# A change to a kernel

A Trainium2 kernel in raw Bass. Each change is traced through the code before it is run; then its result is given, and at the end why.

## The inputs

From the reference program:

~~~python
kernel_name = 'mk_gnn_preln_d2_gnn_r8_310ea3'
~~~

The reference program's inputs, by name, type and shape:

~~~text
x: float32 [6250, 64]
src: int32 [206250]
dst: int32 [206250]
L0_gnn_W1: float32 [64, 128]
L0_gnn_b1: float32 [128]
L0_gnn_W2: float32 [128, 128]
L0_gnn_b2: float32 [128]
L0_gnn_W3: float32 [128, 128]
L0_gnn_b3: float32 [128]
L0_gnn_W4: float32 [128, 64]
L0_gnn_b4: float32 [64]
L1_gnn_WM1: float32 [64, 128]
L1_gnn_bM1: float32 [128]
L1_gnn_WM2: float32 [128, 128]
L1_gnn_bM2: float32 [128]
L1_gnn_WM3: float32 [128, 64]
L1_gnn_bM3: float32 [64]
L1_gnn_WU1: float32 [128, 128]
L1_gnn_bU1: float32 [128]
L1_gnn_WU2: float32 [128, 128]
L1_gnn_bU2: float32 [128]
L1_gnn_WU3: float32 [128, 64]
L1_gnn_bU3: float32 [64]
~~~

## The kernel

This version passes the check below. Parts that the changes do not touch are left out, as marked.

~~~python
import numpy as np
import concourse.bass as bass
from concourse import mybir
from contextlib import ExitStack, contextmanager
FP32 = mybir.dt.float32
BF16 = mybir.dt.bfloat16
I32 = mybir.dt.int32
I16 = mybir.dt.int16
FP32R = mybir.dt.float32r
FP16 = mybir.dt.float16
U16 = mybir.dt.uint16
U8 = mybir.dt.uint8
FP8 = mybir.dt.float8e4
ALU = mybir.AluOpType
ACT = mybir.ActivationFunctionType
AX = mybir.AxisListType
P = 128
N = 6250
E = 206250
F = 64
H = 128
NW = -(-N // P)
NCH = -(-E // P)
EP = (NCH + 1) * P
NPIV = -(-NCH // P)
FAR = 64 * P
RUN = 64
NU = -(-NW // 2)
NA = NW + NW % 2
FX = F + 1
FT = F + 2
FXP = 3 * FT + 2
TAG = 8192
SMALLEST = 2.0 ** -9
FP16_OF_BF16_ONE = 1.875
GROUP = 32
GROUPS = P // GROUP
HOT_RING = 5
CNT_RING = 3
SHORT = 3
TURNS = [(0, 3), (3, 5), (5, 7)]
LAST_TURNS = [(0, 2), (2, 3), (3, 4)]
KEY_RING = 4
A_RING = 2
BYTE_RING = 2
STEP = 4
SPANS = [(0, 2)] + [(w, min(w + STEP, NW)) for w in range(2, NW, STEP)]
PIECE = 7
PIECES = NW // PIECE
BLOCK_AT = [*range(0, NW - 4, 4), NW - 2, NW]
BLOCKS = len(BLOCK_AT) - 1
FIRST_PAIR = [lo // 2 for lo, hi in SPANS]
assert 4 * 512 <= NW * (P - FX) and NW <= 49 and 2 * P * NU < FAR and NW % PIECE == 0 and NW % 4 == 1 and NW % 2
class Phase:
    def __init__(self, nc, tag, sems):
        self.nc, self.tag, self.ctx, self.sems = nc, tag, ExitStack(), sems
    def sb(self, name, shape, dt=FP32):
        return self.ctx.enter_context(self.nc.sbuf_tensor(f"{self.tag}_{name}", shape, dt))
    def ps(self, name, shape, dt=FP32):
        return self.ctx.enter_context(self.nc.psum_tensor(f"{self.tag}_{name}", shape, dt))
    def sem(self, name):
        return self.sems.enter_context(self.nc.semaphore(f"{self.tag}_{name}"))
    def __enter__(self):
        return self
    def __exit__(self, *error):
        return self.ctx.__exit__(*error)
def group_of(u):
    return max(g for g, first in enumerate(FIRST_PAIR) if first <= u)
def steps(u):
    return 8 if u == 0 else 4 if u == NU - 1 else 7
def base(u):
    return sum(steps(v) for v in range(u))
def nodes_of(u, k):
    if u == 0:
        return range(16 * k, 16 * k + 16)
    if u == NU - 1:
        return range(20 * k, min(20 * k + 20, P // 2))
    return range(20 * k - 12 * (k > SHORT), 20 * k + 20 - 12 * (k >= SHORT))
def counted_with(s):
# ... lines 80 to 88 stand in the diff
        h64 = sums[:, :, 0:F]
        xin = xres[:, :, :]
        parts_pad = sb("parts_pad", [P, NW, FXP], BF16)
        parts66 = parts_pad[:, :, 0:3 * FT].rearrange("p w (t f) -> p w t f", f=FT)
        parts64 = parts66[:, :, :, 1:F + 1]
        ramp = sb("ramp", [P, P])
        part = sb("part", [P, 1])
        node128 = sb("node128", [P, NW])
        cut = sb("cut", [P, 1])
        node = sb("node", [P, NW])
        node_half = sb("node_half", [P, NW])
        grid_lo = sb("grid_lo", [P, P], BF16)
        grid_a = sb("grid_a", [P, NA], BF16)
        ones = sb("ones", [P, P])
        tri = sb("tri", [P, P])
        ident_b = sb("ident_b", [P, P], BF16)
        minus_b = sb("minus_b", [P, P], BF16)
        small_b = sb("small_b", [P, P], BF16)
        piv = sb("piv", [P, NPIV], I16)
        piv_bits = sb("piv_bits", [P, 2, NPIV], I16)
        piv_key = sb("piv_key", [P, 2, NPIV])
        piv_lo = sb("piv_lo", [P, NPIV, P], BF16)
        piv_hi = sb("piv_hi", [P, NPIV, NW], BF16)
        hist = sb("hist", [P, NW])
        hist_sum = sb("hist_sum", [P, NW])
        ones_w = sb("ones_w", [P, NW])
        row_f = sb("row_f", [P, NW])
        row128 = sb("row128", [P, NW])
        row_i = sb("row_i", [P, NW], I32)
        rows = sb("rows", [P, NW, P], I16)
        below = piv_lo[:, 0:STEP, :]
        below_n = sb("below_n", [P, NW])
        start_i = sb("start_i", [P, NW], I32)
        tag_parts = sb("tag_parts", [P, 2, NW])
        key_bytes = sb("key_bytes", [P, BYTE_RING, 4, 2 * RUN], BF16)
        keys_t = sb("keys_t", [P, KEY_RING, 2, P, 2], BF16)
        pairs = [sb(f"cnts{i}", [P, 2, NW, P // 2], U16) for i in range(A_RING)]
        cnts = [t[:, :, :, :].bitcast(FP8) for t in pairs]
        stats = sb("stats", [P, 5, NW])
        eps = sb("eps", [P, 1])
        hot_lo = [sb(f"hot_lo{i}", [P, GROUP, P], BF16) for i in range(HOT_RING)]
        hot_a = [sb(f"hot_a{i}", [P, P, NA], FP16) for i in range(2)]
        tmp = pairs[A_RING - 1][:, :, :, :].rearrange("p t w f -> p (t w f)").bitcast(FP32).rearrange("p (w f) -> p w f", f=F)
        ps_cnt = [ph.ps(f"ps_cnt{i}", [P, 2, 512]) for i in range(CNT_RING)]
        ps_out = [ph.ps(f"ps_out{i}", [P, 2, 256]) for i in range(2)]
        ps_key = [bank[:, 0, 512 - 2 * P:512].rearrange("p (k n) -> p k n", k=2) for bank in ps_cnt]
        first_keys = [ps_key[2], ps_key[0], ps_cnt[0][:, 1, 512 - 2 * P:512].rearrange("p (k n) -> p k n", k=2)]
        ps_hist, ps_row = ps_out[1][:, 0, 0:NW], ps_out[1][:, 0, 64:64 + NW]
        consts = ph.sem("constants_ready")
        tags = ph.sem("tag_columns")
        links = ph.sem("vector_steps")
        piv_in = ph.sem("pivots_loaded")
        x_in = ph.sem("x_loaded")
        piv_hot = ph.sem("pivot_one_hots")
        hist_out = ph.sem("histogram_out")
        hist_ready = ph.sem("histogram_ready")
        ranked = ph.sem("pivots_ranked")
        rows_known = ph.sem("rows_known")
        rows_in = [ph.sem(f"rows_in{i}") for i in range(2)]
        compared = ph.sem("rows_compared")
        halves_ready = ph.sem("halves_ready")
        starts_known = ph.sem("starts_known")
        edges_in = [ph.sem(f"edges_in{g}") for g in range(len(SPANS))]
        keyed = ph.sem("keyed")
        keys_copied = ph.sem("keys_copied")
        hot_ready = ph.sem("hot_ready")
        first_turned = ph.sem("first_keys_turned")
        counted = ph.sem("counted")
        copied = ph.sem("counts_copied")
        summed_out = ph.sem("window_summed")
        totalled = ph.sem("totalled")
        stored = [ph.sem(f"stored{i}") for i in range(A_RING)]
        summed, averaged, centred, squared, squares_summed, rooted, inverted, normalized = (
            ph.sem("norm_" + n) for n in ("summed", "averaged", "centred", "squared", "squares_summed", "rooted",
                                          "inverted", "normalized"))
        part0, rest, part1, rest2, part2 = (ph.sem(n) for n in ("part0", "rest", "part1", "rest2", "part2"))
        shares = [slice(NW * i // 4, NW * (i + 1) // 4) for i in range(4)]
        def wide(row, w):
            return stats[:, row, w, None].broadcast_to([P, w.stop - w.start, F])
        def both(u):
            return min(2, NW - 2 * u)
        sevenths = [slice(q * PIECE, (q + 1) * PIECE) for q in range(PIECES)]
        def left_over(q):
            return ps_out[q % 2][:, :, :].rearrange("p t f -> p (t f)")[:, 0:PIECE * F].rearrange("p (w f) -> p w f", f=F)
        with nc.Block() as block:
            @block.sync
            def _(sp):
# ... lines 176 to 178 left out
                for u in range(NU):
                    sp.wait_ge(copied, base(u + 1))
                    for i in range(PIECES):
                        sp.dma_start(dram["counts"][i, :, 2 * u:2 * u + both(u), :],
                                     pairs[u % A_RING][:, 0:both(u), i * PIECE:(i + 1) * PIECE, :].bitcast(U8).rearrange("p w c d -> p w (c d)")
                                     ).then_inc(stored[u % A_RING], 16)
                for i in range(A_RING):
                    sp.wait_ge(stored[i], 16 * PIECES * len(range(i, NU, A_RING)))
# ... lines 187 to 199 left out
                nc.gpsimd.iota(tag_parts[:, 1, :], [[P, NW]], TAG, 0, **kw).then_inc(tags, 1)
                nc.gpsimd.memset(parts66[:, :, 2, 0:FT:F + 1], 0.0).then_inc(tags, 1)
                def gather_rows(g, lo, hi):
                    for w in range(lo, hi):
                        nc.gpsimd.indirect_dma_start(rows[:, w, :], None, a["dst_rows"],
                                                     bass.IndirectOffsetOnAxis(ap=row_i[:, w:w + 1], axis=0)
                                                     ).then_inc(rows_in[g % 2], 16)
                def gather_edges(g, lo, hi):
                    pool.wait_ge(starts_known, g + 1)
                    for w in range(lo, hi):
                        nc.gpsimd.indirect_dma_start(edges[:, w, :, :].rearrange("p e k -> p (e k)"), None, a["edges"],
                                                     bass.IndirectOffsetOnAxis(ap=start_i[:, w:w + 1], axis=0)
                                                     ).then_inc(edges_in[g], 16)
                pool.wait_ge(rows_known, 1)
                gather_rows(0, *SPANS[0])
                gather_rows(1, SPANS[1][0], SPANS[1][1] - 1)
                gather_edges(0, *SPANS[0])
                gather_rows(1, SPANS[1][1] - 1, SPANS[1][1])
                gather_rows(2, *SPANS[2])
                gather_edges(1, *SPANS[1])
                gather_rows(3, *SPANS[3])
                pool.wait_ge(tags, 3)
                for t in range(2):
                    nc.gpsimd.tensor_scalar(parts66[:, :, t, 0:FT:F + 1], tag_parts[:, t, :, None].broadcast_to([P, NW, 2]), 1 / SMALLEST,
                                            None, ALU.mult).then_inc(tags, 1)
                for g in range(2, len(SPANS)):
                    gather_edges(g, *SPANS[g])
                    if g + 2 < len(SPANS):
                        gather_rows(g + 2, *SPANS[g + 2])
            @block.vector
            def _(dve):
                v = nc.vector
                done = [0]
                def link(ins):
                    done[0] += 1
                    ins.then_inc(links, 1)
                    dve.wait_ge(links, done[0])
                def find_pivots():
                    dve.wait_ge(consts, 3)
                    v.tensor_scalar(tri[:, :], ramp[:, :], part[:, 0:1], None, ALU.is_gt)
                    v.tensor_scalar(ident_b[:, :], ramp[:, :], part[:, 0:1], None, ALU.is_equal)
                    v.tensor_scalar(minus_b[:, :], ramp[:, :], part[:, 0:1], -1.0, ALU.is_equal, ALU.mult)
                    v.tensor_scalar(small_b[:, :], ramp[:, :], part[:, 0:1], SMALLEST, ALU.is_equal, ALU.mult)
                    dve.wait_ge(piv_in, 16)
                    v.tensor_scalar(piv_bits[:, 0, :], piv[:, :], 127, None, ALU.bitwise_and)
                    link(v.tensor_scalar(piv_bits[:, 1, :], piv[:, :], 7, None, ALU.logical_shift_right))
                    link(v.tensor_copy(piv_key[:, :, :], piv_bits[:, :, :]))
                    v.tensor_tensor(piv_lo[:, :, :], ramp[:, None, :].broadcast_to([P, NPIV, P]),
                                    piv_key[:, 0, :, None].broadcast_to([P, NPIV, P]), ALU.is_equal)
                    v.tensor_tensor(piv_hi[:, :, :], ramp[:, None, 0:NW].broadcast_to([P, NPIV, NW]),
                                    piv_key[:, 1, :, None].broadcast_to([P, NPIV, NW]), ALU.is_equal).then_inc(piv_hot, 1)
                def sum_pivots():
                    dve.wait_ge(hist_out, 1)
                    link(v.tensor_copy(hist[:, :], ps_hist))
                    dve.wait_ge(consts, 9)
                    v.tensor_scalar(node_half[:, :], node[:, :], -0.5, None, ALU.add).then_inc(halves_ready, 1)
                    link(v.tensor_tensor_scan(hist_sum[:, :], ones_w[:, :], hist[:, :], 0.0, ALU.mult, ALU.add))
                    v.tensor_tensor(hist_sum[:, :], hist_sum[:, :], hist[:, :], ALU.subtract).then_inc(hist_ready, 1)
                def find_rows():
                    dve.wait_ge(ranked, 1)
                    link(v.tensor_scalar(row_f[:, :], ps_row, -1.0, 0.0, ALU.add, ALU.max))
                    v.tensor_scalar(row128[:, :], row_f[:, :], float(P), float(P // 2), ALU.mult, ALU.add)
                    v.tensor_copy(row_i[:, :], row_f[:, :]).then_inc(rows_known, 1)
                def find_starts(g):
                    lo, hi = SPANS[g]
                    dve.wait_ge(compared, hi)
                    v.scalar_tensor_tensor(start_i[:, lo:hi], below_n[:, lo:hi], 0.5, row128[:, lo:hi], ALU.mult, ALU.add).then_inc(starts_known, 1)
                def match(hot, grid, k, width, u, c, n):
                    shape = [P, n, width // 2, 2]
                    return v.tensor_tensor(hot.rearrange("p c (k t) -> p c k t", t=2),
                                           grid[:, :].rearrange("p (k t) -> p k t", t=2)[:, None, :, :].broadcast_to(shape),
                                           keys_t[:, u % KEY_RING, k, c:c + n, None, :].broadcast_to(shape), ALU.is_equal)
                def chunk_hots(u, c, n):
                    if c == 0:
                        dve.wait_ge(keys_copied, u + 1)
                        if u >= 2:
                            dve.wait_ge(counted, base(u - 1))
                    match(hot_a[u % 2][:, c:c + n, :], grid_a, 1, NA, u, c, n)
                def lane_hots(u, q):
                    s = u * GROUPS + q
# ... lines 280 to 290 stand in the diff
                def norm_mean(q):
                    dve.wait_ge(summed, q + 1)
                    v.tensor_scalar(stats[:, 1, shares[q]], stats[:, 0, shares[q]], 1.0 / F, None, ALU.mult).then_inc(averaged, 1)
                def norm_centre(q):
                    dve.wait_ge(averaged, q + 1)
                    v.tensor_tensor(h64[:, shares[q], :], xin[:, shares[q], :], wide(1, shares[q]),
                                    ALU.subtract).then_inc(centred, 1)
                def norm_squares(q):
                    dve.wait_ge(squared, q + 1)
                    v.tensor_reduce(stats[:, 2, shares[q]], tmp[:, shares[q], :], AX.X, ALU.add).then_inc(squares_summed, 1)
                def norm_invert():
                    dve.wait_ge(rooted, 1)
                    link(v.reciprocal(stats[:, 4, :], stats[:, 3, :]))
                def norm_scale(q):
                    v.scalar_tensor_tensor(h64[:, sevenths[q], :], h64[:, sevenths[q], :], 0.0, wide(4, sevenths[q]), ALU.max,
                                           ALU.mult).then_inc(normalized, 1)
                v.memset(eps[:, :], 1e-5 * SMALLEST ** 2)
                find_pivots()
                sum_pivots()
                find_rows()
                dve.wait_ge(x_in, 16)
                for q in range(4):
                    norm_total(q)
                for q in range(4):
                    norm_mean(q)
                for q in range(4):
                    norm_centre(q)
                    if q == 1:
                        find_starts(0)
                for q in range(4):
                    norm_squares(q)
                chunk_hots(0, 0, GROUP)
                lane_hots(0, 0)
                find_starts(1)
                norm_invert()
                for q in range(PIECES):
                    norm_scale(q)
                chunk_hots(0, GROUP, GROUP)
                lane_hots(0, 1)
                chunk_hots(0, 2 * GROUP, GROUP)
                lane_hots(0, 2)
                find_starts(2)
                chunk_hots(0, 3 * GROUP, GROUP)
                lane_hots(0, 3)
                for u in range(1, NU):
                    last = u == NU - 1
                    if u > 1:
                        chunk_hots(u, 0, P // 2 if last else P)
                    for q in range(GROUPS // 2 if last else GROUPS):
# ... lines 340 to 353 stand in the diff
            def _(act):
                def take_bytes(u):
                    g = group_of(u)
                    to = key_bytes[:, u % BYTE_RING, :, :].rearrange("p k (w e) -> p k w e", e=RUN)
                    source = edges[:, 2 * u:2 * u + both(u), :, :].bitcast(U8).broadcast_to([P, 2, RUN, 4])
                    act.wait_ge(edges_in[g], 16 * (SPANS[g][1] - SPANS[g][0]))
                    nc.scalar.activation(to[:, 0, :, :], source[:, :, :, 0], ACT.Identity, scale=1 / 64)
                    nc.scalar.activation(to[:, 1, :, :], source[:, :, :, 1], ACT.Identity, scale=-4.0)
                    nc.scalar.activation(to[:, 2, :, :], source[:, :, :, 0], ACT.Sign, bias=cut[:, 0:1])
                def take_distances(u):
                    to = key_bytes[:, u % BYTE_RING, 3, :].rearrange("p (w e) -> p w e", e=RUN)
                    for t in range(2):
                        w = min(2 * u + t, NW - 1)
                        last = nc.scalar.activation(to[:, t, :], edges[:, w, :, 1], ACT.Identity, bias=node128[:, w:w + 1],
                                                    scale=float(-P))
                    last.then_inc(keyed, 1)
                def copy_keys(u, b):
                    act.wait_ge(counted, b + 1)
                    if u >= KEY_RING:
                        act.wait_ge(hot_ready, GROUPS * (u - KEY_RING + 1))
                    if u < NU - 1:
                        nc.scalar.activation(keys_t[:, u % KEY_RING, :, :, :], ps_key[b % CNT_RING][:, :, :, None].broadcast_to([P, 2, P, 2]),
                                             ACT.Identity, scale=64.0).then_inc(keys_copied, 1)
                        return
                    for t in range(2):
                        e = slice(t * RUN, (t + 1) * RUN)
                        last = nc.scalar.activation(keys_t[e, u % KEY_RING, :, 0:P // 2, :],
                                                    ps_key[b % CNT_RING][e, :, t * P // 2:(t + 1) * P // 2, None].broadcast_to([RUN, 2, P // 2, 2]),
                                                    ACT.Identity, scale=64.0)
                    last.then_inc(keys_copied, 1)
                def copy_counts(u, k):
                    b = base(u) + k
                    if k == 0 and u >= A_RING:
                        act.wait_ge(stored[u % A_RING], 16 * PIECES * (u // A_RING))
                        act.wait_ge(summed_out, 2 * (u - A_RING) + 2)
                    if k == 0 and u == A_RING - 1:
                        act.wait_ge(squares_summed, 4)
                    act.wait_ge(counted, b + 1)
                    d = nodes_of(u, k)
                    to = pairs[u % A_RING][:, :, :, :]
                    if u == NU - 1:
                        to = to[:, 0, :, :].rearrange("p a (t n) -> p t a n", t=2)
                    nc.scalar.activation(to[:, :, :, d.start // 2:d.stop // 2],
                                         ps_cnt[b % CNT_RING][:, :, 0:len(d) // 2 * NW].rearrange("p t (n a) -> p t a n", a=NW),
                                         ACT.Copy, bias=0.01, scale=256 / FP16_OF_BF16_ONE).then_inc(copied, 1)
                def compare_rows(g, first=0, stop=2 * STEP):
                    lo, hi = SPANS[g]
                    act.wait_ge(rows_in[g % 2], 16 * sum(b - a for a, b in SPANS[g % 2:g + 1:2]))
                    if g:
                        act.wait_ge(compared, lo)
                    for w in range(lo + first, min(lo + stop, hi)):
                        nc.scalar.activation(below[:, w - lo, :], rows[:, w, :], ACT.Sign, bias=node_half[:, w:w + 1], scale=-1.0,
                                             accum_out=below_n[:, w:w + 1]).then_inc(compared, 1)
                def copy_first_keys(u):
                    act.wait_ge(first_turned, u + 1)
                    nc.scalar.activation(keys_t[:, u, :, :, :], first_keys[u][:, :, :, None].broadcast_to([P, 2, P, 2]),
                                         ACT.Identity, scale=64.0).then_inc(keys_copied, 1)
                def copy_first(lo, hi):
                    for k in range(lo, hi):
                        copy_counts(0, k)
                def round0(q):
                    act.wait_ge(normalized, q + 1)
                    nc.scalar.activation(parts64[:, sevenths[q], 0, 0:F], h64[:, sevenths[q], :], ACT.Identity).then_inc(part0, 1)
                def round1(q):
                    act.wait_ge(rest, q + 1)
                    nc.scalar.activation(parts64[:, sevenths[q], 1, 0:F], left_over(q), ACT.Identity).then_inc(part1, 1)
                def round2(q):
                    act.wait_ge(rest2, q + 1)
                    nc.scalar.activation(parts64[:, sevenths[q], 2, 0:F], left_over(q), ACT.Identity).then_inc(part2, 1)
                act.wait_ge(halves_ready, 1)
                nc.scalar.activation(key_bytes[:, 0, 0, 0:1], node_half[:, 0:1], ACT.Sign)
                compare_rows(0)
                for q, w in enumerate(shares):
                    act.wait_ge(centred, q + 1)
                    nc.scalar.activation(tmp[:, w, :], h64[:, w, :], ACT.Square).then_inc(squared, 1)
                act.wait_ge(consts, 9)
                take_bytes(0)
                take_distances(0)
                copy_first_keys(0)
                compare_rows(1)
# ... lines 434 to 439 left out
                round1(0)
                round0(3)
                round1(1)
                round2(0)
                compare_rows(2)
                round2(1)
                round0(4)
                take_bytes(1)
                take_distances(1)
                copy_first(2, 4)
                copy_first_keys(1)
                round1(2)
                round0(5)
                round1(3)
                round2(2)
                round2(3)
                copy_first(4, 6)
                take_bytes(2)
                take_distances(2)
                round0(6)
                round1(4)
                copy_first_keys(2)
                round1(5)
                round2(4)
                compare_rows(3)
                round2(5)
                round1(6)
                round2(6)
                copy_first(6, steps(0))
                for u in range(1, NU):
                    for k in range(steps(u)):
                        if k == SHORT and 0 < u < NU - 2:
                            copy_keys(u + 2, base(u) + k)
                        copy_counts(u, k)
                        if 0 < u < NU - 2 and k == 0:
                            take_bytes(u + 2)
                        if 0 < u < NU - 2 and k == 1:
                            take_distances(u + 2)
                        for g in range(4, len(SPANS)):
                            pair, at = compare_step(g)
                            if u == pair and 0 <= k - at < -(-(SPANS[g][1] - SPANS[g][0]) // 2):
                                compare_rows(g, 2 * (k - at), 2 * (k - at) + 2)
            @block.tensor
            def _(pe):
                def turn_keys(u, to):
                    pe.wait_ge(keyed, u + 1)
                    low, tile, top, away = (key_bytes[:, u % BYTE_RING, i, :] for i in range(4))
                    nc.tensor.matmul(to, top, minus_b[:, None, :].broadcast_to([P, 2, P]), start=True, stop=False)
                    nc.tensor.matmul(to[:, 0, :], low, ident_b[:, :], start=False, stop=False)
                    nc.tensor.matmul(to[:, 1, :], tile, ident_b[:, :], start=False, stop=False)
                    return nc.tensor.matmul(to[:, 1, :], away, ident_b[:, :], start=False, stop=True)
                def count(u, k):
                    b = base(u) + k
                    d = nodes_of(u, k)
                    if b >= CNT_RING:
                        pe.wait_ge(copied, b - CNT_RING + 1)
                    if b in (2, 6):
                        pe.wait_ge(keys_copied, 1 if b == 2 else 3)
                    if k == SHORT and 0 < u < NU - 2:
                        turn_keys(u + 2, ps_key[b % CNT_RING])
                    for odd in range(2):
                        kind = (BF16, FP16)[odd]
                        for j, c in enumerate(d[odd::2]):
                            s = u * GROUPS + c // GROUP
                            if c % GROUP == 0:
                                pe.wait_ge(hot_ready, s + 1)
                            for t in range(2):
                                e = slice(t * RUN, (t + 1) * RUN)
                                last = nc.tensor.matmul(ps_cnt[b % CNT_RING][:, t, j * NW:(j + 1) * NW],
                                                        hot_lo[s % HOT_RING][e, c % GROUP, :].bitcast(kind),
                                                        hot_a[u % 2][e, c, 0:NW].bitcast(kind),
                                                        start=(c == d[0]), stop=(c == d[-1]))
                    last.then_inc(counted, 1)
                def use(u, lo, hi):
                    for t in range(lo, hi):
                        w, c = 2 * u + t // (NW + 1), t % (NW + 1)
                        to = ps_out[u % 2][:, w % 2, 0:3 * FX].rearrange("p (t f) -> p t f", f=FX)
                        with_check = slice(w % 2, w % 2 + FX)
                        if t == 0:
                            pe.wait_ge(copied, base(u + 1))
# ... lines 520 to 526 stand in the diff
                            last = nc.tensor.matmul(to, cnts[u % A_RING][:, w % 2, c, :],
                                                    parts66[:, c, :, with_check], start=(c == 0), stop=False)
                        else:
                            last = nc.tensor.matmul(to, small_b[:, :], parts66[:, w, :, with_check],
                                                    start=False, stop=True)
                        if c == NW:
                            last.then_inc(summed_out, 1)
                pe.wait_ge(piv_hot, 1)
                for j in range(NPIV):
                    last = nc.tensor.matmul(ps_hist, piv_lo[:, j, :], piv_hi[:, j, :], start=(j == 0), stop=(j == NPIV - 1))
                last.then_inc(hist_out, 1)
                pe.wait_ge(hist_ready, 1)
                nc.tensor.matmul(ps_row, tri[:, :], hist[:, :], start=True, stop=False)
                nc.tensor.matmul(ps_row, ones[:, :], hist_sum[:, :], start=False, stop=True).then_inc(ranked, 1)
                pe.wait_ge(consts, 9)
                turn_keys(0, first_keys[0]).then_inc(first_turned, 1)
                def take_first(q):
                    pe.wait_ge(part0, q + 1)
                    if q >= 2:
                        pe.wait_ge(part2, q - 1)
                    nc.tensor.matmul(left_over(q), ident[:, :], h64[:, sevenths[q], :], start=True, stop=False)
                    nc.tensor.matmul(left_over(q), minus_b[:, :], parts64[:, sevenths[q], 0, 0:F], start=False, stop=True).then_inc(rest, 1)
                def take_second(q):
                    pe.wait_ge(part1, q + 1)
                    nc.tensor.matmul(left_over(q), minus_b[:, :], parts64[:, sevenths[q], 1, 0:F], start=False, stop=True,
                                     skip_group_check=True).then_inc(rest2, 1)
                def count_first(lo, hi):
                    for k in range(lo, hi):
                        count(0, k)
                count_first(0, 2)
                take_first(0)
                take_first(1)
                take_second(0)
                take_second(1)
                take_first(2)
                take_first(3)
                count_first(2, 4)
                pe.wait_ge(copied, 4)
                turn_keys(1, first_keys[1]).then_inc(first_turned, 1)
                take_second(2)
                take_second(3)
                count_first(4, 6)
                take_first(4)
                take_first(5)
                turn_keys(2, first_keys[2]).then_inc(first_turned, 1)
                take_second(4)
                take_second(5)
                take_first(6)
                take_second(6)
                count_first(6, steps(0))
                for u in range(1, NU):
                    for i, (lo, hi) in enumerate(TURNS if u < NU - 1 else LAST_TURNS):
                        third = 2 * (NW + 1) * i // len(TURNS), 2 * (NW + 1) * (i + 1) // len(TURNS)
                        if u == 1:
                            use(0, *third)
                        for k in range(lo, hi):
                            count(u, k)
                        if u > 1:
                            use(u - 1, *third)
                use(NU - 1, 0, both(NU - 1) * (NW + 1))
def counts_of(pattern):
    table, seen = [], {}
    for engine in pattern:
        seen[engine] = seen.get(engine, 0) + 1
        table.append((engine, seen[engine]))
    return table
RAW_RING = 4
WIDE_RING = 3
AHEAD = 2
EXPAND = counts_of(["pool"] * AHEAD + [("dve", "act")[(e % PIECES) % 2] for e in range(AHEAD, BLOCKS * PIECES)]
                   + [("dve", "act", "pool", "dve", "act", "pool", "dve")[e % PIECES] for e in range(BLOCKS * PIECES)])
LATER = BLOCKS * PIECES
ORDER = [(b, i) for b in range(BLOCKS) for i in range(PIECES)]
ORDER += [(b, i) for b in range(2) for i in range(PIECES - 1)] + [(b, PIECES - 1) for b in range(2)]
ORDER += [(b, i) for b in range(2, BLOCKS) for i in range(PIECES)]
LAST_PIECE = [LATER + ORDER[LATER:].index((b, PIECES - 1)) for b in range(BLOCKS)]
STEPS = ["m1", "m2", "m3", "ty", "w3", "w4", "tx", "th", "u3", "u2", "tu", "u1"]
def place(step, b):
    if step[0] == "u":
        return LAST_PIECE[b] + {"u1": 2, "u2": 4, "u3": 6}[step] + (b == 1)
# ... lines 607 to 626 left out
def net(nc, sems, dram, xres, sums, hT, edges, seen_sums, ident, W, Bc, left, out, hints, checked_all, general_path):
    general_sync, general_gpsimd, general_vector, general_scalar, general_tensor = general_path
    with Phase(nc, "net", sems) as ph:
        sb = ph.sb
        first = sb("first", [P, NW, 2 * H], FP32R)
        flat_sums = sums.rearrange("p w f -> p (w f)")
# ... lines 633 to 714 left out
        def features_of(w, rows):
            return flat_sums[:, w * FX + 1 - w % 2:w * FX + 1 - w % 2 + rows]
# ... lines 717 to 741 left out
        with nc.Block() as block:
# ... lines 743 to 809 left out
            def _(dve):
# ... lines 811 to 857 left out
                def centre(b):
# ... lines 859 to 862 left out
                    v.tensor_reduce(stats[:, 0, 0:n], by_turn(xres[:, w, :], b), AX.X, ALU.add).then_inc(n_sum, 1)
# ... lines 864 to 869 left out
                def sum_squares(b):
                    dve.wait_ge(n_square, b + 1)
                    v.tensor_reduce(stats[:, 2, 0:size(b)], flat(squares, b), AX.X, ALU.add).then_inc(n_sqsum, 1)
# ... lines 873 to 943 left out
                def compare():
# ... lines 945 to 949 left out
                    v.tensor_reduce(totals[:, 0:1], tally[:, 0, :], AX.X, ALU.add).then_inc(checks, 1)
# ... lines 951 to 953 left out
                    v.tensor_reduce(totals[:, 1:2], tally[:, 2, :], AX.X, ALU.add).then_inc(checked, 1)
# ... lines 955 to 1298 left out
def general(nc, sems, a, ident, W, Bc, left, out, hints, checked_all):
    with Phase(nc, "any", sems) as ph:
# ... lines 1301 to 1319 left out
        total = sb("total", [P, H])
# ... lines 1321 to 1323 left out
        ps_out = [ph.ps(f"ps_out{i}", [P, 3 * H]) for i in range(2)]
# ... lines 1325 to 1332 left out
        column_in, scattered, totalled, added = (
            [ph.sem(f"{n}{k}") for k in range(3)] for n in ("column_in", "scattered", "totalled", "added"))
# ... lines 1335 to 1337 left out
        sums = [(parts64, F, h64, True), (parts[:, :, :, :], H, feat[:, :, :], True), (parts64, F, z64, False)]
# ... lines 1339 to 1385 left out
        def general_vector(dve, flagged):
# ... lines 1387 to 1392 left out
            def normalize(k):
                wide = [P, NW, F]
                link(v.tensor_reduce(stats[:, 0, :], x[:, :, :], AX.X, ALU.add))
# ... lines 1396 to 1398 left out
                v.tensor_reduce(stats[:, 2, :], rest[:, :, 0:F], AX.X, ALU.add).then_inc(summed, 1)
# ... lines 1400 to 1408 left out
            def begin(k):
                p, width, acc, with_self = sums[k]
                for w in range(NW):
                    if with_self:
                        link(v.tensor_tensor(total[:, 0:width], p[:, w, 2, :], p[:, w, 1, :], ALU.add))
                        v.tensor_tensor(acc[:, w, :], total[:, 0:width], p[:, w, 0, :], ALU.add).then_inc(added[k], 1)
                    else:
                        link(v.memset(total[:, 0:width], 0.0))
                        v.tensor_copy(acc[:, w, :], total[:, 0:width]).then_inc(added[k], 1)
                    dve.wait_ge(added[k], w + 1)
            def add_columns(k):
                p, width, acc, with_self = sums[k]
                with dve.Fori(0, NCH) as i:
# ... lines 1422 to 1430 left out
                    for w in range(NW):
                        dve.wait_ge(scattered[k], i * NW + (w + 1))
                        v.tensor_reduce(total[:, 0:width],
                                        ps_out[w % 2][:, 0:3 * width].rearrange("p (t f) -> p f t", f=width), AX.X,
                                        ALU.add).then_inc(totalled[k], 1)
                        dve.wait_ge(totalled[k], i * NW + (w + 1))
                        v.tensor_tensor(acc[:, w, :], acc[:, w, :], total[:, 0:width], ALU.add).then_inc(added[k], 1)
# ... lines 1438 to 1474 left out
        def general_scalar(act, flagged, before):
# ... lines 1476 to 1478 left out
            def take(k):
                width = sums[k][1]
# ... lines 1481 to 1501 left out
        def general_tensor(pe, flagged):
            def add_columns(k):
                p, width, acc, with_self = sums[k]
                with pe.Fori(0, NCH) as i:
# ... lines 1506 to 1511 left out
                    for w in range(NW):
                        pe.wait_ge(added[k], i * NW + (NW + max(w - 1, 0)))
                        nc.tensor.matmul(ps_out[w % 2][:, 0:3 * width], dst_hot[:, w, :], message[:, 0:3 * width],
# ... lines 1515 to 1543 left out
def gnn(nc, a, out):
    with ExitStack() as ctx:
# ... lines 1546 to 1553 left out
        sums = hT[:, NW * (P - FX):NW * P].rearrange("p (w f) -> p w f", f=FX)
# ... lines 1555 to 1606 left out
        build(nc, ctx, dram, a, xres, sums, edges, seen_sums, ident, load_rest)
        checked_all = ctx.enter_context(nc.semaphore("checked_all"))
        general_path = general(nc, ctx, a, ident, W, Bc, left, out, hints, checked_all)
        net(nc, ctx, dram, xres, sums, hT, edges, seen_sums, ident, W, Bc, left, out, hints, checked_all, general_path)
# ... lines 1611 to 1631 left out
~~~

## The check

Each version is built for the chip and then run in the instruction-level simulator with its race detector on. The run must end, and the outputs must be finite and agree with the reference within bounds. A version can fail by a data race, a semaphore race, a deadlock, NaN or inf, wrong values, a read of memory that it has not written, or a refusal by the build. The simulator fills memory that was never written with NaN and refuses most reads of bytes that still belong to an earlier tile.

## Change 1, to the kernel above

~~~diff
--- before.py
+++ after.py
@@ -80,9 +80,9 @@
     u, q = divmod(s, GROUPS)
     return base(u) + 1 + max(k for k in range(steps(u)) if nodes_of(u, k).start < GROUP * (q + 1))
 def compare_step(g):
-    return {4: (2, 1)}.get(g, (FIRST_PAIR[g] - 5, 1))
+    return {4: (2, 1), 5: (4, 1)}.get(g, (FIRST_PAIR[g] - 6, 1))
 def starts_at(g):
-    return {3: (1, 3)}.get(g, (FIRST_PAIR[g] - 4, 1))
+    return {3: (1, 3), 4: (3, 1), 5: (5, 1)}.get(g, (FIRST_PAIR[g] - 5, 1))
 def build(nc, sems, dram, a, xres, sums, edges, seen_sums, ident, load_rest):
     with Phase(nc, "build", sems) as ph:
         sb = ph.sb
@@ -280,11 +280,9 @@
                     if s >= HOT_RING:
                         dve.wait_ge(counted, counted_with(s - HOT_RING))
                     match(hot_lo[s % HOT_RING][:, :, :], grid_lo, 0, P, u, GROUP * q, GROUP).then_inc(hot_ready, 1)
-                def total_pair(u):
-                    n = both(u)
-                    dve.wait_ge(summed_out, 2 * u + n)
-                    v.tensor_reduce(sums[:, 2 * u:2 * u + n, :],
-                                    ps_out[u % 2][:, 0:n, 0:3 * FX].rearrange("p w (t f) -> p w f t", t=3), AX.X,
+                def total(w):
+                    dve.wait_ge(summed_out, w + 1)
+                    v.tensor_reduce(sums[:, w, :], ps_out[w // 2 % 2][:, w % 2, 0:3 * FX].rearrange("p (t f) -> p f t", t=3), AX.X,
                                     ALU.add).then_inc(totalled, 1)
                 def norm_total(q):
                     v.tensor_reduce(stats[:, 0, shares[q]], xin[:, shares[q], :], AX.X, ALU.add).then_inc(summed, 1)
@@ -340,14 +338,16 @@
                         if u == 1:
                             chunk_hots(u, GROUP * q, GROUP)
                         lane_hots(u, q)
-                        if q == 0 and u >= 3:
-                            total_pair(u - 3)
+                        if q in (0, 2) and u >= 3:
+                            total(2 * (u - 3) + q // 2)
                         for g in range(3, len(SPANS)):
                             if (u, q) == starts_at(g):
                                 find_starts(g)
-                for u in range(NU - 3, NU):
-                    total_pair(u)
-                dve.wait_ge(totalled, NU)
+                    if last:
+                        total(2 * (u - 3) + 1)
+                for w in range(2 * (NU - 3), NW):
+                    total(w)
+                dve.wait_ge(totalled, NW)
                 v.tensor_copy(seen_sums[:, 0:NW:2, :], sums[:, 0:NW:2, 0:1])
                 link(v.tensor_copy(seen_sums[:, 1:NW:2, :], sums[:, 1:NW:2, F:FX]))
             @block.scalar
@@ -520,7 +520,7 @@
                             if u == 0:
                                 pe.wait_ge(tags, 5)
                             if u >= 2:
-                                pe.wait_ge(totalled, u - 1)
+                                pe.wait_ge(totalled, 2 * (u - 1))
                         if u == 0 and t < NW and c % PIECE == 0:
                             pe.wait_ge(part2, c // PIECE + 1)
                         if c < NW:
~~~

### Trace

1. The diff, hunk by hunk.
 - `compare_step` and `starts_at`: when ACT compares span g and when DVE computes its starts. Touches `rows`, `below`, `below_n`, `start_i`, and semaphores `compared`, `starts_known`, `rows_in`, `edges_in`.
 - `total_pair(u)` becomes `total(w)`: reads one half of `ps_out[w // 2 % 2]`, writes `sums[:, w, :]`, waits `summed_out >= w + 1`, adds 1 to `totalled`.
 - DVE main loop: totals at q 0 and q 2 from u = 3, one extra in the last trip, and a tail loop with final wait `totalled >= NW`.
 - PE `use`: `totalled >= u - 1` becomes `totalled >= 2 * (u - 1)`.

2. Constants. NW = 49, NU = 25. SPANS has 13 entries: (0,2), (2,6), ..., (46,49). FIRST_PAIR[g] = 2g - 1 for g >= 1. base(1) = 8, and later pairs take 7 steps except the last with 4.

3. Comparison schedule. Now g = 4 is at (2,1), g = 5 at (4,1), g = 6 at (5,1), g = 7 at (7,1), ..., g = 12 at (17,1). Starts: g = 3 at (1,3), 4 at (3,1), 5 at (5,1), 6 at (6,1), 7 at (8,1), ..., 12 at (18,1). Both lists rise, so `starts_known` still counts g + 1 in order. Each comparison takes k = 1 and k = 2, two windows each; g = 12 takes two and one.

4. Could DVE wait for ever in `find_starts`? For g = 6 it stands at u = 6, q = 1 and waits `compared >= 22`. SPANS[6] = (22,26), so hi is 26 and the wait is `compared >= 26`; the value 22 was lo. ACT supplies it at u = 5, k = 1 and 2, which needs counts of pair 5 and rows of span 6. DVE finished the hots of pair 5 before u = 6. The rows come from `gather_rows(g + 2, ...)` after `gather_edges(4)`, which waits `starts_known >= 5`, given by DVE at (3,1). For g = 12, DVE (18,1) waits on ACT (17,2), whose rows follow starts of span 10 at (14,1). No cycle.

5. Are edges present in time? `take_bytes(u + 2)` for span 6, first pair 11, runs at ACT u = 9; the starts are at DVE u = 6. For span 12, pair 23 is taken at u = 21, starts at u = 18. `act.wait_ge(edges_in[g], ...)` closes the arrival.

6. Can `rows_in[g % 2]` be met by the wrong gather? The gather of g + 2 follows `pool.wait_ge(starts_known, g + 1)`, which follows `compared >= hi` of g, which follows the ACT wait on rows of g. `below` is rewritten only after `act.wait_ge(compared, lo)`. `rows`, `below_n` and `start_i` are indexed by w with no ring. The moved schedule closes.

7. Coverage of totals. At u = 3: q 0 does w 0, q 2 does w 1. At u = 12: w 18 and 19. At u = 23: w 40 and 41. At u = 24 only q 0 and 1 run: w 42, then `if last` does w 43. The tail does 44 to 48. Each of the 49 windows is totalled once, in order, so 49 increments meet `totalled, NW`.

8. Reuse of a bank. `use(u)` at t = 0 waits `totalled >= 2 * (u - 1)`, meaning windows 0 to 2(u-2)+1. For u = 2, 2 covers windows 0 and 1 of `ps_out[0]`; for u = 24, 46 covers 44 and 45. No overwrite of an unread sum from an earlier pair.

9. Does this wait close a cycle? PE trip u runs `use(u - 1)` after the first counts and needs `totalled >= 2 * (u - 2)`. The last such window is 2(u-3)+1, totalled by DVE after `lane_hots(u, 2)`. That call has s - 5 = 4(u-1)+1, counts of the previous pair, already issued by PE. The total needs `use(u - 3)`, complete in PE trip u - 2. At u = 24 PE needs 44, given by `total(43)` after `lane_hots(24, 1)`, whose ring wait is for pair 23. At worst PE stalls; no deadlock.

10. Operands. `ps_out[...][:, w % 2, 0:195]` rearranged to p f t gives [128, 65, 3]; the output is [128, 65]. One PSUM input, SBUF output, fp32 PSUM: legal for DVE.

11. Bank occupancy. `ps_out{i}` is [P, 2, 256] fp32, 2 x 256 x 4 = 2048 bytes, exactly one bank. Windows 2u and 2u + 1 share that bank and all four quadrants. PE writes window 2u for t = 0..49, then window 2u + 1 for t = 50..99 in the same bank. `last.then_inc(summed_out, 1)` fires at the end of each window.

12. Is a DVE read of the even window ordered with PE writes to the odd one? Formerly `dve.wait_ge(summed_out, 2 * u + n)` put the read after both windows. Now the wait for an even w is w + 1, which the even window's own last matmul meets. The next PE instruction writes the odd half with no wait on DVE: the waits inside `use` stand under t == 0, or apply to u = 0 and its parts only.

13. Does another DVE wait order it in the main loop? At trip u, `chunk_hots` waits `counted >= base(u - 1)`, and `lane_hots(u, 0)` waits the same value, the last count of pair u - 2. In PE trip u - 2 the final third of `use(u - 3)`, t = 66..99, is issued after that count. Those 34 matmuls write window 2(u-3)+1, while `total(2(u-3))` may read the same bank. Nothing orders them; only the duration of the one-hot work separates them.

14. The tail removes even that separation. After `total(45)`, DVE reaches `total(46)` with `summed_out >= 47`. `use(23)` runs in PE trip 24: thirds 0..32, 33..65, 66..99. Window 46 ends at t = 49, inside the second third, and t = 50 follows directly into `ps_out[1]`, the bank `total(46)` then reads. DVE has no remaining hots, since `total(43)` already came after the last of them and PE needed it before t = 0. The read therefore runs beside up to 50 matmuls of window 47.

15. Does the byte separation help? The halves are disjoint, and the odd window's `start=True` clears written-bits but not data, so the values of window 46 survive in bytes. The Trainium skill's PSUM page says a TensorE write and a VectorE access on one bank and quadrant collide even at disjoint columns, raising an error and mostly returning wrong read data. All 128 partitions are used on both sides, so no quadrant separates them.

16. Weighing. The schedule shift, total counts, reuse waits and shapes close. One fault remains: the even-window totals read a bank in which PE is writing the odd window. It is possible from `total(0)` onward and practically certain at `total(46)`. The forecast is a PSUM bank conflict. The remaining chance of passing lies in a detector that compares only bytes.

Verdict before the run: it fails with a data race (chance of passing: 22 in 100).

### Result

The version failed with a data race.

~~~text
PsumBankConflict: PSUM bank conflict (core 0): DVE READ(build_ps_out1) and the earlier PE WRITE(build_ps_out1) both use PSUM bank 7, partitions 0-31, and nothing orders them: the earlier instruction is PE instruction #1009 and engine DVE is only synchronized with PE instructions through #990.
Prior Instruction I-2945 :  PE Matmult out=[dt.float32@build_ps_out1_set+256:[[512, 128], [1, 195]]] in=[dt.bfloat16@build_parts_pad_set+6801:[[9800, 128], [66, 3], [1, 65]], dt.float8e4@build_cnts1_set+10624:[[12544, 128], [1, 128]]] start_tensor_calc=False stop_tensor_calc=False tile_size=(128, 128) tile_position=(0, 0) 
Current Instruction I-765 : DVE TensorReduce wait:S[build_window_summed]>=3 out=[dt.float32@hT_set+3217:[[6272, 128], [1, 65]]] in=[dt.float32@build_ps_out1_set:[[512, 128], [1, 65], [65, 3]]] op=AluOpType.add axis=AxisListType.X  update:S[build_totalled]++1
~~~

## Trying a fix

Steps 12 and 13 found it. DVE waits `build_window_summed` >= 3, so this is `total(2)` reading `build_ps_out1`; PE #1009 writes offset +256, window 3, in bank 7, ordered only through #990. An even total must wait for both windows of its pair.

~~~diff
--- before.py
+++ after.py
@@ -282,5 +282,5 @@
                     match(hot_lo[s % HOT_RING][:, :, :], grid_lo, 0, P, u, GROUP * q, GROUP).then_inc(hot_ready, 1)
                 def total(w):
-                    dve.wait_ge(summed_out, w + 1)
+                    dve.wait_ge(summed_out, 2 * (w // 2) + both(w // 2))
                     v.tensor_reduce(sums[:, w, :], ps_out[w // 2 % 2][:, w % 2, 0:3 * FX].rearrange("p (t f) -> p f t", t=3), AX.X,
                                     ALU.add).then_inc(totalled, 1)
~~~

The wait becomes 2u + 2 for either window of a full pair and 49 for window 48, so no matmul of the pair remains when DVE reads its bank; the next pair waits on `totalled`. In trip u the wait needs `use(u - 3)`, issued in PE trip u - 2, as in the unchanged kernel. The tail waits need no later total. The split and the moved schedule stay. The main risk is a fault of the shifted comparisons that this conflict hid. Chance of passing: 91 in 100.

The patched version passed the check.

The run confirms that the wait on the whole pair removes the bank conflict and that the shifted comparisons hide no second fault under this check; the patched version was not run on a chip. It cures the fault. It gives up only the even total's overlap with the odd window's matmuls. In the forecast, "the next pair waits on `totalled`" is loose as protection of the bank: the next pair uses the other tile, and the next use of this one is two pairs on, where `totalled >= 2 * (u - 1)` covers both windows read here.

## Why change 1 failed

Deciding rule, from the message and the Trainium skill's PSUM page: accesses by two engines to one bank and quadrant must be ordered, even at disjoint columns. Before the change, `total_pair` waited for both windows of the pair, and later use of the bank waited on `totalled`. On a chip, overlap raises PSUM_COLLISION and mostly returns wrong read data (not run).

The trace in hindsight. The forecast of failure was right. Steps 11 and 12 decided it; step 13 located the unordered last third, where the reported write lies.

Step 16, "possible from `total(0)` onward", is false, and so is step 13's "Nothing orders them" at u = 3. PE trip 1 issues each `use(0, *third)` before that third's counts, so `counted >= base(2)` covers all of `use(0)`. The first unordered read is `total(2)`, as reported.

Step 4, "waits `compared >= 22`", is false and corrected there: `SPANS[6]` is (22, 26), so the wait is for 26.

The result settles step 16's doubt about a detector that compares only bytes: for accesses by two engines to PSUM, as here, it works by bank and quadrant. The clash at `total(46)` follows from the code but was not reached.

To carry over. When a PSUM read of a multi-part tile is split into per-part reads with earlier waits, check whether the parts share a bank and quadrant that another engine may still be writing; disjoint columns do not separate them.
